# A change to a kernel

A Trainium2 kernel in Tile for eight cores. Each change is traced through the code before it is run; then its result is given, and at the end why.

## The inputs

From the reference program:

~~~python
kernel_name = 'mk_seq_preln_d1_jaxref_r4_ef8656'
~~~

The reference program's inputs, by name, type and shape, before any split over the cores:

~~~text
L0_attn_hidden_states: bfloat16 [1, 2048, 512]
L0_attn_in_proj_w: bfloat16 [512, 2576]
L0_attn_conv_w: bfloat16 [1536, 4]
L0_attn_conv_b: bfloat16 [1536]
L0_attn_dt_bias: bfloat16 [16]
L0_attn_A_log: bfloat16 [16]
L0_attn_D: bfloat16 [16]
L0_attn_norm_w: bfloat16 [1024]
L0_attn_out_proj_w: bfloat16 [1024, 512]
L0_attn_ln1_w: bfloat16 [512]
L0_attn_ln2_w: bfloat16 [512]
L0_attn_gate_w: bfloat16 [512, 2048]
L0_attn_up_w: bfloat16 [512, 2048]
L0_attn_down_w: bfloat16 [2048, 512]
L0_ffn_Wr: bfloat16 [512, 8]
L0_ffn_Wg: bfloat16 [8, 512, 352]
L0_ffn_Wu: bfloat16 [8, 512, 352]
L0_ffn_Wd: bfloat16 [8, 352, 512]
~~~

## The kernel

This version passes the check below.

~~~python
from contextlib import ExitStack
import numpy as np
import ml_dtypes
import concourse.bass as bass
import concourse.tile as tile
from concourse import mybir
from concourse.kernels.custom_comms.operand import DstId, remote_transfer
from concourse.libnrt import (
    PhysicalAddress,
    get_dma_mask_from_physical,
    logical_to_physical_core_id,
)
BF = mybir.dt.bfloat16
F32 = mybir.dt.float32
U32 = mybir.dt.uint32
AF = mybir.ActivationFunctionType
OP = mybir.AluOpType
AX = mybir.AxisListType
P = 128
NCORE = 8
GROUPS = [list(range(8))]
T = 256
D = 512
H = 16
EPS = 1e-5
NSLOT = 64
A = "L0_attn_"
def input_shard_spec():
    return {}
def bc(ap, axis, n):
    ap = ap.unsqueeze(axis)
    shape = list(ap.shape)
    shape[axis] = n
    return ap.to_broadcast(shape)
def to_first(arm):
    rank = arm.logical % NCORE
    def route(r):
        src = logical_to_physical_core_id(arm.logical - rank + r, arm.node_id_4, trn_type="TRN2")
        dst = logical_to_physical_core_id(arm.logical - rank, arm.node_id_4, trn_type="TRN2")
        return dst, get_dma_mask_from_physical(src, dst)
    dst, mask = route(rank)
    total = sum(bin(route(r)[1]).count("1") for r in range(NCORE))
    return rank, dst, mask, total
def kernel(tc, ins, outs):
    nc = tc.nc
    out = outs[0]
    bf16 = ml_dtypes.bfloat16
    ident_np = np.eye(P).astype(bf16)
    tri_np = np.triu(np.ones((P, P), np.float32))
    mneg_np = np.where(np.tril(np.ones((P, P)), -1) > 0, -1e30, 0.0).astype(bf16)
    swap_np = np.roll(np.eye(P), 64, axis=1).astype(bf16)
    sel48_np = np.zeros((P, H), np.float32)
    selc_np = np.zeros((48, 8, 2, 64), np.float32)
    for h in range(H):
        for s in range(3):
            sel48_np[s * H + h, h] = 1.0
            selc_np[s * H + h, h // 2, h % 2, :] = 1.0
    selc_np = selc_np.reshape(48, 1024).astype(bf16)
    const_np = np.concatenate(
        [ident_np, tri_np.view(bf16), mneg_np, swap_np, sel48_np.astype(bf16)], axis=1)
    NC_ = const_np.shape[1]
    const2_np = np.concatenate(
        [np.triu(np.ones((P, P))).astype(bf16),
         np.tile(np.arange(1, 129, dtype=np.float32), (P, 1)).view(bf16)], axis=1)
    core_np = np.zeros((NCORE, 24), np.float32)
    for r in range(NCORE):
        core_np[r, :r] = 1.0
        core_np[r, 8] = 1.0 if r > 0 else 0.0
        core_np[r, 16:24] = np.arange(8)
    const_d = nc.inline_tensor(const_np, name="c_const")
    selc_d = nc.inline_tensor(selc_np, name="c_selc")
    const2_d = nc.inline_tensor(const2_np, name="c_const2")
    core_d = nc.inline_tensor(core_np.astype(bf16), name="c_core")
    with (
        tc.tile_pool(name="wts", bufs=1) as wp,
        tc.tile_pool(name="const", bufs=1) as cp,
        tc.tile_pool(name="act", bufs=1) as ap_,
        tc.tile_pool(name="wk", bufs=2) as wk,
        tc.tile_pool(name="ps", bufs=8, space=bass.MemoryType.PSUM) as pp,
        ExitStack() as ordered,
    ):
        def bank(dt=F32):
            n = 512 if dt == F32 else 1024
            return pp.tile([P, n], dt, name="bank", tag="bank")
        ET = mybir.EngineType
        ordered.enter_context(tc.manual_schedule(engines={ET.PE, ET.DVE, ET.Activation, ET.Pool, ET.SP}))
        pid = nc.sync.partition_id()
        x = ins[A + "hidden_states"][0]
        xt = cp.tile([P, 2, D], BF, name="xt")
        xh = cp.tile([3, D], BF, name="xh")
        rows = cp.tile([1, 72], BF, name="rows")
        const = cp.tile([P, NC_], BF, name="const")
        vrow = cp.tile([16, P], BF, name="vrow")
        vrow2 = cp.tile([12, P], BF, name="vrow2")
        flag = cp.tile([3, 1], BF, name="flag")
        wrow = cp.tile([12, 512], BF, name="wrow")
        selc = cp.tile([48, 1024], BF, name="selc")
        ident = const[:, 0:128]
        tri = const[:, 128:384].bitcast(F32)
        mneg = const[:, 384:512]
        swap = const[:, 512:640]
        sel48 = const[0:48, 640:656]
        nc.scalar.dma_start(out=const[:], in_=const_d[:, :])
        nc.sync.dma_start(
            out=xt[:], in_=x[bass.ds(pid * T, T), :].rearrange("(c p) d -> p c d", p=P))
        nc.sync.dma_start(out=xh[:], in_=x[bass.ds(((pid + 7) % 8) * T + T - 3, 3), :])
        nc.gpsimd.dma_start(out=wrow[:], in_=ins[A + "conv_w"].rearrange("(t p) k -> t (p k)", p=P))
        nc.gpsimd.dma_start(out=vrow[0:4, :], in_=ins[A + "ln1_w"].rearrange("(k p) -> k p", p=P))
        nc.gpsimd.dma_start(out=vrow[4:16, :], in_=ins[A + "conv_b"].rearrange("(t p) -> t p", p=P))
        nc.scalar.dma_start(out=rows[:, 0:16], in_=ins[A + "dt_bias"][:].unsqueeze(0))
        nc.scalar.dma_start(out=rows[:, 16:32], in_=ins[A + "A_log"][:].unsqueeze(0))
        nc.gpsimd.dma_start(out=rows[:, 32:48], in_=ins[A + "D"][:].unsqueeze(0))
        pid_a = nc.scalar.partition_id()
        nc.scalar.dma_start(out=rows[:, 48:72], in_=core_d[bass.ds(pid_a, 1), :])
        nc.scalar.dma_start(out=flag[:], in_=core_d[bass.ds(pid_a, 1), 8:9].to_broadcast([3, 1]))
        win_d = ins[A + "in_proj_w"].rearrange("(k p) n -> p k n", p=P)
        w_in = wp.tile([P, 4, 1552], BF, name="w_in", tag="WA")
        w_z = wp.tile([P, 4, 1024], BF, name="w_z", tag="WB")
        for k in range(2):
            (nc.scalar if k else nc.sync).dma_start(out=w_in[:, 2 * k:2 * k + 2], in_=win_d[:, 2 * k:2 * k + 2, 1024:2576])
        nc.sync.dma_start(out=w_z[:], in_=win_d[:, :, 0:1024])
        nc.sync.dma_start(out=vrow2[0:4, :], in_=ins[A + "ln2_w"].rearrange("(k p) -> k p", p=P))
        nc.sync.dma_start(out=vrow2[4:12, :], in_=ins[A + "norm_w"].rearrange("(k p) -> k p", p=P))
        nc.sync.dma_start(out=selc[:], in_=selc_d[:, :])
        const2 = cp.tile([P, 384], BF, name="const2")
        nc.sync.dma_start(out=const2[:], in_=const2_d[:, :])
        trib = const2[:, 0:128]
        iota1 = const2[:, 128:384].bitcast(F32)
        wo = wp.tile([P, 8, D], BF, name="wo")
        nc.sync.dma_start(out=wo[:], in_=ins[A + "out_proj_w"].rearrange("(k p) n -> p k n", p=P))
        wgate = wp.tile([P, 4, 2048], BF, name="wgate", tag="WG")
        wup = wp.tile([P, 4, 2048], BF, name="wup", tag="WU")
        gd = ins[A + "gate_w"].rearrange("(k p) n -> p k n", p=P)
        ud = ins[A + "up_w"].rearrange("(k p) n -> p k n", p=P)
        def load_ffn(q):
            s = slice(q * 1024, (q + 1) * 1024)
            nc.sync.dma_start(out=wgate[:, :, s], in_=gd[:, :, s])
            nc.sync.dma_start(out=wup[:, :, s], in_=ud[:, :, s])
        load_ffn(0)
        wdown = wp.tile([P, 16, D], BF, name="wdown")
        wr = cp.tile([P, 4, 8], BF, name="wr")
        st = cp.tile([P, 3, 6], F32, name="st")
        mv = cp.tile([P, 3, 2], F32, name="mv")
        mhalf = cp.tile([P, 3], F32, name="mhalf")
        sc1 = cp.tile([P, 3, 3], F32, name="sc1")
        ones_r = cp.tile([1, P], BF, name="ones_r")
        ones_f = cp.tile([P, P], F32, name="ones_f")
        ones_b = cp.tile([P, 1], BF, name="ones_b")
        warm = cp.tile([P, 4], F32, name="warm")
        nc.gpsimd.memset(mhalf[:], -0.5)
        nc.gpsimd.memset(warm[:], 1.0)
        nc.gpsimd.tensor_tensor(out=warm[:, 1:2], in0=warm[:, 0:1], in1=mhalf[:, 0:1], op=OP.pow)
        nc.scalar.activation(out=warm[:, 2:3], in_=warm[:, 0:1], func=AF.Exp)
        nc.gpsimd.memset(ones_f[:], 1.0)
        nc.gpsimd.memset(ones_b[:], 1.0)
        nc.vector.memset(ones_r[:], 1.0)
        lm = cp.tile([P, 16, 8], F32, name="lm")
        nc.vector.memset(lm[:], 0.0)
        def stats(sl, src):
            nc.vector.bn_stats(out=st[sl], in_=src)
        wz = cp.tile([P, 512], BF, name="wz")
        nc.vector.memset(wz[:], 0.0)
        for c in range(2):
            nc.vector.bn_stats(out=st[:, c], in_=xt[:, c])
        for c in range(2):
            nc.vector.bn_aggr(out=mv[:, c], in_=st[:, c])
        nc.vector.tensor_scalar(out=sc1[:, 0:2, 0], in0=mv[:, 0:2, 1], scalar1=1.0 + EPS,
                                scalar2=EPS * EPS, op0=OP.mult, op1=OP.add)
        nc.gpsimd.tensor_tensor(out=sc1[:, 0:2, 0], in0=sc1[:, 0:2, 0], in1=mhalf[:, 0:2], op=OP.pow)
        wbank = bank()
        def warm_pe(n):
            for _ in range(n):
                nc.tensor.matmul(wbank[:], lhsT=wz[:, 0:P], rhs=wz[:], start=True, stop=True, skip_group_check=True)
        warm_pe(8)
        ptv_ = bank(BF)
        nc.tensor.transpose(out=ptv_[:, 0:16], in_=vrow[:], identity=ident[0:16, 0:16])
        for k in range(4):
            nc.tensor.transpose(out=ptv_[:, 16 + 12 * k:28 + 12 * k],
                                in_=wrow[:].rearrange("t (p k) -> t k p", k=4)[:, k], identity=ident[0:12, 0:12])
        vT = cp.tile([P, 64], F32, name="vT")
        nc.scalar.copy(out=vT[:], in_=ptv_[:, 0:64])
        ln1, cbf = vT[:, 0:4], vT[:, 4:16]
        cw = vT[:, 16:64].rearrange("p (k t) -> p k t", k=4)
        diag = ap_.tile([P, 12, 4, P], BF, name="diag", tag="bigA")
        for t in (0, 1):
            for k in range(4):
                nc.scalar.activation(out=diag[:, t, k], in_=ident, func=AF.Copy, scale=cw[:, k, t:t + 1])
        warm_pe(8)
        ht = cp.tile([P, 2, D], BF, name="ht")
        hh = cp.tile([3, D], BF, name="hh")
        xn = cp.tile([P, 2, D], F32, name="xn")
        hT = cp.tile([P, 4, 259], BF, name="hT")
        pts = [bank(BF) for c in range(3)]
        for c in range(2):
            nc.vector.tensor_scalar(out=ht[:, c], in0=xt[:, c], scalar1=mv[:, c, 0:1],
                                    scalar2=sc1[:, c, 0:1], op0=OP.subtract, op1=OP.mult)
            ptv = pts[c][:, 0:512].rearrange("p (k t) -> p k t", k=4)
            for k in range(4):
                nc.tensor.transpose(out=ptv[:, k, :], in_=ht[:, c, k * P:(k + 1) * P], identity=ident)
        prow = bank()
        nc.tensor.matmul(prow[:, 0:72], lhsT=ones_r[:], rhs=rows[:], start=True, stop=True)
        bcr = cp.tile([P, 72], F32, name="bcr")
        nc.scalar.copy(out=bcr[:], in_=prow[:, 0:72])
        dtb, alog, dsk = bcr[:, 0:16], bcr[:, 16:32], bcr[:, 32:48]
        coret, iota = bcr[:, 48:64], bcr[:, 64:72]
        ea = cp.tile([P, H], F32, name="ea")
        nc.scalar.activation(out=ea[:], in_=alog, func=AF.Exp)
        nc.vector.bn_stats(out=st[0:3, 2], in_=xh[:])
        nc.vector.bn_aggr(out=mv[0:3, 2], in_=st[0:3, 2])
        nc.vector.tensor_scalar(out=sc1[0:3, 2, 0:1], in0=mv[0:3, 2, 1:2], scalar1=1.0 + EPS,
                                scalar2=EPS * EPS, op0=OP.mult, op1=OP.add)
        nc.gpsimd.tensor_tensor(out=sc1[0:3, 2, 0:1], in0=sc1[0:3, 2, 0:1], in1=mhalf[0:3, 0:1], op=OP.pow)
        for c in range(2):
            nc.vector.tensor_tensor(out=hT[:, :, 3 + c * P:3 + (c + 1) * P],
                                    in0=pts[c][:, 0:512].rearrange("p (k t) -> p k t", k=4),
                                    in1=bc(ln1, 2, P), op=OP.mult)
        nc.vector.tensor_tensor(out=sc1[0:3, 2, 0:1], in0=sc1[0:3, 2, 0:1], in1=flag[:], op=OP.mult)
        nc.vector.tensor_scalar(out=hh[:], in0=xh[:], scalar1=mv[0:3, 2, 0:1],
                                scalar2=sc1[0:3, 2, 0:1], op0=OP.subtract, op1=OP.mult)
        pthv = pts[2][:, 0:16].rearrange("p (k t) -> p k t", k=4)
        def halo():
            for k in range(4):
                nc.tensor.transpose(out=pthv[:, k, 0:3], in_=hh[:, k * P:(k + 1) * P], identity=ident[0:3, 0:3])
            nc.vector.tensor_tensor(out=hT[:, :, 0:3], in0=pthv[:, :, 0:3], in1=bc(ln1, 2, 3), op=OP.mult)
        recv = ap_.tile([P, 8, 528], BF, name="recv", tag="RA")
        exchange = ExitStack()
        cc = exchange.enter_context(tc.collective(replica_groups=GROUPS, shared_outs=[recv[:]], sems=1))
        for t in range(2, 12):
            nc.gpsimd.tensor_tensor(out=diag[:, t], in0=bc(ident, 1, 4), in1=bc(cw[:, :, t], 2, P), op=OP.mult)
        pdt = bank()
        for c in range(2):
            for k in range(4):
                nc.tensor.matmul(pdt[:, c * H:(c + 1) * H], lhsT=hT[:, k, 3 + c * P:3 + (c + 1) * P],
                                 rhs=w_in[:, k, 1536:1552], start=(k == 0), stop=(k == 3))
        halo()
        dt = cp.tile([P, 2, H], F32, name="dt")
        s_ = [cp.tile([P, 2, H], F32, name=f"sp{i}") for i in range(6)]
        xr, au, u, w1, ln_, dd = s_
        nc.vector.tensor_tensor(out=xr[:], in0=pdt[:, 0:32].rearrange("p (c h) -> p c h", c=2),
                                in1=bc(dtb, 1, 2), op=OP.add)
        nc.vector.scalar_tensor_tensor(out=au[:], in0=xr[:], scalar=-1.0, in1=xr[:], op0=OP.mult, op1=OP.min)
        nc.scalar.activation(out=u[:], in_=au[:], func=AF.Exp)
        nc.vector.tensor_scalar(out=w1[:], in0=u[:], scalar1=2.0, scalar2=None, op0=OP.add)
        nc.vector.reciprocal(out=w1[:], in_=w1[:])
        nc.vector.scalar_tensor_tensor(out=dd[:], in0=u[:], scalar=2.0, in1=w1[:], op0=OP.mult, op1=OP.mult)
        nc.vector.scalar_tensor_tensor(out=w1[:], in0=dd[:], scalar=0.25, in1=dd[:], op0=OP.mult, op1=OP.mult)
        nc.vector.tensor_scalar(out=ln_[:], in0=w1[:], scalar1=1.0 / 13, scalar2=None, op0=OP.mult)
        for n in (11, 9, 7, 5, 3):
            nc.vector.scalar_tensor_tensor(out=ln_[:], in0=ln_[:], scalar=1.0 / n, in1=w1[:], op0=OP.add, op1=OP.mult)
        nc.vector.scalar_tensor_tensor(out=ln_[:], in0=ln_[:], scalar=1.0, in1=dd[:], op0=OP.add, op1=OP.mult)
        nc.vector.scalar_tensor_tensor(out=dt[:], in0=xr[:], scalar=0.0, in1=ln_[:], op0=OP.max, op1=OP.add)
        dA = cp.tile([P, 2, H], F32, name="dA")
        nc.vector.scalar_tensor_tensor(out=dA[:], in0=dt[:], scalar=-1.0, in1=bc(ea[:], 1, 2),
                                       op0=OP.mult, op1=OP.mult)
        pre = ap_.tile([P, 12, 259], BF, name="pre", tag="Q0")
        cact = ap_.tile([P, 12, T], BF, name="cact", tag="Q1")
        def in_proj(t):
            ps = bank()
            for k in range(4):
                nc.tensor.matmul(ps[:, 0:259], lhsT=w_in[:, k, t * P:(t + 1) * P], rhs=hT[:, k, :],
                                 start=(k == 0), stop=(k == 3))
            if t < 6:
                nc.scalar.copy(out=pre[:, t], in_=ps[:, 0:259])
            else:
                nc.vector.tensor_copy(out=pre[:, t], in_=ps[:, 0:259])
        def conv_act(t, pcv):
            nc.scalar.activation(out=cact[:, t], in_=pcv[:, 0:T], func=AF.Silu, bias=cbf[:, t:t + 1])
        def conv(t):
            pcv = bank()
            for k in range(4):
                nc.tensor.matmul(pcv[:, 0:T], lhsT=diag[:, t, k, :], rhs=pre[:, t, k:k + T],
                                 start=(k == 0), stop=(k == 3))
            conv_act(t, pcv)
        in_proj(0)
        in_proj(1)
        in_proj(2)
        conv(0)
        in_proj(3)
        conv(1)
        in_proj(4)
        conv(2)
        conv(3)
        pc = bank()
        dA2 = dA[:].rearrange("p c h -> p (c h)")
        nc.tensor.matmul(pc[:, 0:32], lhsT=tri, rhs=dA2, start=True, stop=True)
        nc.tensor.matmul(pc[:, 32:64], lhsT=ones_f[:], rhs=dA2, start=True, stop=True)
        dac = cp.tile([P, 2, H], F32, name="dac")
        tot = cp.tile([P, 2, H], F32, name="tot")
        nc.vector.tensor_copy(out=dac[:].rearrange("p c h -> p (c h)"), in_=pc[:, 0:32])
        nc.vector.tensor_copy(out=tot[:].rearrange("p c h -> p (c h)"), in_=pc[:, 32:64])
        dif = cp.tile([P, 2, H], F32, name="dif")
        nc.vector.tensor_tensor(out=dif[:], in0=tot[:], in1=dac[:], op=OP.subtract)
        ds = cp.tile([P, 2, H], F32, name="ds")
        nc.scalar.activation(out=ds[:], in_=dif[:], func=AF.Exp)
        dtd = cp.tile([P, 2, H], BF, name="dtd")
        nc.vector.tensor_tensor(out=dtd[:], in0=ds[:], in1=dt[:], op=OP.mult)
        totc = cp.tile([P, 2, 8], F32, name="totc")
        for hf in range(2):
            rs_ = slice(hf * 64, (hf + 1) * 64)
            nc.vector.tensor_copy(
                out=totc[rs_], in_=tot[rs_].rearrange("p c (t f) -> p c t f", f=2)[:, :, :, hf])
        cdec = cp.tile([P, 2, 8], F32, name="cdec")
        nc.scalar.activation(out=cdec[:], in_=totc[:], func=AF.Exp)
        in_proj(5)
        xb_tok = ap_.tile([P, 2, 512], BF, name="xb_tok")
        for c in range(2):
            pt = bank(BF)
            for t in range(4):
                nc.tensor.transpose(out=pt[:, t * P:(t + 1) * P], in_=cact[:, t, c * P:(c + 1) * P],
                                    identity=ident)
            nc.vector.tensor_copy(out=xb_tok[:, c], in_=pt[:, 0:512])
        def heads(tile_, c):
            return tile_[:, c].rearrange("p (g j n) -> p g j n", g=4, j=4)
        def per_head(s, c):
            return bc(s[:, c].rearrange("p (g j) -> p g j", g=4), 3, 64)
        xdtd = ap_.tile([P, 2, 1024], BF, name="xdtd", tag="Q2")
        xdt = ap_.tile([P, 2, 1024], BF, name="xdt", tag="Q3")
        xD = ap_.tile([P, 2, 1024], BF, name="xD", tag="Q4")
        xvs = [bc(xb_tok[:, c, 0:256].rearrange("p (g n) -> p g n", g=4), 2, 4) for c in range(2)]
        for c in range(2):
            eng = nc.gpsimd if c else nc.vector
            eng.tensor_tensor(out=heads(xdtd, c), in0=xvs[c], in1=per_head(dtd, c), op=OP.mult)
        conv(4)
        in_proj(6)
        conv(5)
        in_proj(7)
        pst = []
        for c in range(2):
            ps = bank()
            for g in range(4):
                for hf in range(2):
                    nc.tensor.matmul(
                        ps[hf * 64:(hf + 1) * 64, g * P:(g + 1) * P].rearrange("p (a n) -> p a n", a=2),
                        lhsT=xb_tok[:, c, 256 + g * 64:256 + (g + 1) * 64],
                        rhs=xdtd[:, c, g * 256:(g + 1) * 256].rearrange("p (a f n) -> p a f n", a=2, f=2)[:, :, hf],
                        start=True, stop=True, skip_group_check=True)
            pst.append(ps)
        stA = ap_.tile([P, 8, 64], F32, name="stA", tag="ST")
        send = ap_.tile([P, 528], BF, name="send")
        nc.scalar.copy(out=stA[:].rearrange("p k n -> p (k n)"), in_=pst[0][:])
        stmp = ap_.tile([P, 8, 64], F32, name="stmp", tag="SB")
        nc.vector.tensor_tensor(out=stmp[:], in0=pst[0][:].rearrange("p (k n) -> p k n", k=8),
                                in1=bc(cdec[:, 1], 2, 64), op=OP.mult)
        nc.vector.tensor_tensor(out=send[:, 0:512].rearrange("p (n k) -> p k n", k=8), in0=stmp[:],
                                in1=pst[1][:].rearrange("p (k n) -> p k n", k=8), op=OP.add)
        nc.vector.tensor_tensor(out=send[:, 512:528].bitcast(F32), in0=totc[:, 0], in1=totc[:, 1], op=OP.add)
        zs = ap_.tile([P, 8, T], BF, name="zs", tag="Q5")
        mt = ap_.tile([P, 2, H, P], BF, name="mt", tag="MT")
        ed = ap_.tile([P, 8, T], BF, name="ed", tag="Q2")
        cs = ap_.tile([P, 8, T], BF, name="cs", tag="Q6")
        inc = cc.remote_dma_broadcast_einops(recv[:], send[:], remote_sem=cc.sems[0],
                                             repeat="R p f -> S p R f")
        nc.gpsimd.memset(wgate[:, 0, 1024:1026], 0.0)
        load_ffn(1)
        nc.sync.dma_start(out=wdown[:], in_=ins[A + "down_w"].rearrange("(k p) n -> p k n", p=P))
        nc.sync.dma_start(out=wr[:], in_=ins["L0_ffn_Wr"].rearrange("(k p) e -> p k e", p=P))
        for c in range(2):
            nc.gpsimd.tensor_tensor(out=heads(xD, c), in0=xvs[c],
                                    in1=bc(dsk.rearrange("p (g j) -> p g j", g=4), 3, 64), op=OP.mult)
        for c in range(2):
            nc.gpsimd.tensor_tensor(out=heads(xdt, c), in0=xvs[c], in1=per_head(dt, c), op=OP.mult)
        nc.vector.tensor_scalar(out=sc1[:, 0:2, 1], in0=mv[:, 0:2, 1], scalar1=EPS, scalar2=None, op0=OP.add)
        nc.gpsimd.tensor_tensor(out=sc1[:, 0:2, 1], in0=sc1[:, 0:2, 1], in1=mhalf[:, 0:2], op=OP.pow)
        d3 = cp.tile([P, 2, 3, H], BF, name="d3")
        r1 = cp.tile([P, 2, H], F32, name="r1")
        r2 = cp.tile([P, 2, H], F32, name="r2")
        nc.vector.tensor_copy(out=d3[:, :, 0], in_=dac[:])
        nc.vector.tensor_tensor(out=r1[:], in0=dac[:], in1=d3[:, :, 0], op=OP.subtract)
        nc.vector.tensor_copy(out=d3[:, :, 1], in_=r1[:])
        nc.vector.tensor_tensor(out=r2[:], in0=r1[:], in1=d3[:, :, 1], op=OP.subtract)
        nc.vector.tensor_copy(out=d3[:, :, 2], in_=r2[:])
        pv2 = bank(BF)
        nc.tensor.transpose(out=pv2[:, 0:12], in_=vrow2[:], identity=ident[0:12, 0:12])
        vT2 = cp.tile([P, 12], F32, name="vT2")
        nc.vector.tensor_copy(out=vT2[:], in_=pv2[:, 0:12])
        ln2, nw = vT2[:, 0:4], vT2[:, 4:12]
        conv(6)
        in_proj(8)
        pbs = bank()
        nc.tensor.matmul(pbs[:].rearrange("p (a t) -> p a t", a=2), lhsT=swap, rhs=cact[:, 2:4], start=True,
                         stop=True)
        bsw = cp.tile([P, 2, T], BF, name="bsw")
        nc.vector.tensor_copy(out=bsw[:].rearrange("p a t -> p (a t)"), in_=pbs[:])
        conv(7)
        in_proj(9)
        pd = bank(BF)
        for c in range(2):
            nc.tensor.transpose(out=pd[0:48, c * P:(c + 1) * P],
                                in_=d3[:, c].rearrange("p s h -> p (s h)"), identity=ident)
        dT = cp.tile([48, 2, P], BF, name="dT")
        nc.vector.tensor_copy(out=dT[:].rearrange("p c t -> p (c t)"), in_=pd[0:48, 0:256])
        dTn = cp.tile([48, 2, P], BF, name="dTn")
        nc.scalar.activation(out=dTn[:].rearrange("p c t -> p (c t)"), in_=pd[0:48, 0:256], func=AF.Copy, scale=-1.0)
        conv(8)
        in_proj(10)
        conv(9)
        in_proj(11)
        conv(10)
        conv(11)
        def z_proj(b):
            ps = bank()
            for i in range(2):
                for k in range(4):
                    nc.tensor.matmul(ps[:, i * T:(i + 1) * T],
                                     lhsT=w_z[:, k, (2 * b + i) * P:(2 * b + i + 1) * P],
                                     rhs=hT[:, k, 3:259], start=(k == 0), stop=(k == 3))
            nc.scalar.copy(out=zs[:, 2 * b:2 * b + 2].rearrange("p a t -> p (a t)"), in_=ps[:])
        dbank = {}
        on_pe = [(1, 1), (1, 2), (1, 3)]
        def decay_init(c, un):
            if (c, un) in on_pe:
                return
            gp, hf = un // 2, un % 2
            h0 = 8 * gp + hf
            ps = bank()
            nc.vector.tensor_tensor(out=ps[:].rearrange("p (j q) -> p j q", j=4), in0=bc(mneg, 1, 4),
                                    in1=bc(dac[:, c, h0:h0 + 7:2], 2, P), op=OP.subtract)
            dbank[c, un] = ps
        def decay(c, un):
            gp, hf = un // 2, un % 2
            h0 = 8 * gp + hf
            pe = (c, un) in on_pe
            ps = bank() if pe else dbank.pop((c, un))
            psv = ps[:].rearrange("p (j q) -> p j q", j=4)
            for j in range(4):
                nc.tensor.matmul(psv[:, j], lhsT=bc(sel48[:, h0 + 2 * j], 1, P), rhs=dT[:, c],
                                 start=pe and j == 0, stop=not pe and j == 3, skip_group_check=True)
            if pe:
                nc.tensor.matmul(psv, lhsT=dTn[:, c], rhs=bc(sel48[:, h0:h0 + 7:2], 2, P),
                                 start=False, stop=False, skip_group_check=True)
                nc.tensor.matmul(psv, lhsT=ident, rhs=bc(mneg, 1, 4), start=False, stop=True,
                                 skip_group_check=True)
            lx = wk.tile([P, 512], BF, name="lx", tag="bk", bufs=7)
            nc.scalar.activation(out=lx[:], in_=ps[:], func=AF.Exp)
            pg = bank()
            hs = slice(hf * 64, (hf + 1) * 64)
            for gl in range(2):
                g = 2 * gp + gl
                bt = cact[hs, 2 + gp] if gl == hf else bsw[hs, gp]
                nc.tensor.matmul(pg[:, gl * 256:(gl + 1) * 256].rearrange("p (a q) -> p a q", a=2),
                                 lhsT=bt[:, c * P:(c + 1) * P],
                                 rhs=cact[hs, 4 + 2 * g:6 + 2 * g, c * P:(c + 1) * P], start=True, stop=True,
                                 skip_group_check=True)
            nc.vector.tensor_tensor(out=mt[:, c, 4 * un:4 * un + 4].rearrange("p j q -> p (j q)"),
                                    in0=pg[:], in1=lx[:], op=OP.mult)
        def cscale(b):
            ps = bank()
            for i in range(2):
                t = 2 * b + i
                nc.tensor.matmul(ps[:, i * T:(i + 1) * T], lhsT=selc[:, t * P:(t + 1) * P],
                                 rhs=dT[:].rearrange("p c t -> p (c t)"), start=True, stop=True)
            nc.scalar.activation(out=ed[:, 2 * b:2 * b + 2].rearrange("p a t -> p (a t)"), in_=ps[:], func=AF.Exp)
            nc.gpsimd.tensor_tensor(out=cs[:, 2 * b:2 * b + 2], in0=cact[:, 4 + 2 * b:6 + 2 * b],
                                    in1=ed[:, 2 * b:2 * b + 2], op=OP.mult)
        prev = ap_.tile([P, 2, 8, 64], BF, name="prev")
        wgt = cp.tile([P, 8, 8], BF, name="wgt")
        wex = cp.tile([P, 8, 8], F32, name="wex")
        suf = cp.tile([P, 3, 16, 8], F32, name="suf")
        nc.vector.memset(suf[:], 0.0)
        def weigh():
            nc.vector.tensor_tensor(out=lm[:, 0:8], in0=recv[:, :, 512:528].bitcast(F32),
                                    in1=bc(coret[:, 0:8], 2, 8), op=OP.mult)
            nc.vector.tensor_tensor(out=suf[:, 0, 0:8], in0=lm[:, 1:9], in1=lm[:, 2:10], op=OP.add)
            nc.vector.tensor_tensor(out=suf[:, 1, 0:8], in0=suf[:, 0, 0:8], in1=suf[:, 0, 2:10], op=OP.add)
            nc.vector.tensor_tensor(out=suf[:, 2, 0:8], in0=suf[:, 1, 0:8], in1=suf[:, 1, 4:12], op=OP.add)
            nc.scalar.activation(out=wex[:], in_=suf[:, 2, 0:8], func=AF.Exp)
            nc.vector.tensor_tensor(out=wgt[:], in0=wex[:], in1=bc(coret[:, 0:8], 2, 8), op=OP.mult)
            for j in range(8):
                nc.vector.tensor_tensor(out=recv[:, j, 0:512].rearrange("p (n k) -> p n k", k=8),
                                        in0=recv[:, j, 0:512].rearrange("p (n k) -> p n k", k=8),
                                        in1=bc(wgt[:, j], 1, 64), op=OP.mult)
        def entering():
            pp_ = bank()
            order = range(8)
            for i, j in enumerate(order):
                nc.tensor.matmul(pp_[:], lhsT=ident, rhs=recv[:, j, 0:512], start=(i == 0), stop=(i == 7))
            nc.scalar.copy(out=prev[:, 0], in_=pp_[:].rearrange("p (n k) -> p k n", k=8))
            ptmp = ap_.tile([P, 8, 64], F32, name="ptmp", tag="SB")
            nc.vector.tensor_tensor(out=ptmp[:], in0=pp_[:].rearrange("p (n k) -> p k n", k=8),
                                    in1=bc(cdec[:, 0], 2, 64), op=OP.mult)
            nc.vector.tensor_tensor(out=prev[:, 1], in0=ptmp[:], in1=stA[:], op=OP.add)
        yz = ap_.tile([P, 8, T], BF, name="yz", tag="Q7")
        sq = ap_.tile([P, 8, T], BF, name="sq", tag="SQ")
        ybk = [[None, None], [None, None]]
        def y_diag(c):
            for b in range(2):
                py = bank()
                for i in range(4):
                    k = 4 * b + i
                    nc.tensor.matmul(py[:, i * P:(i + 1) * P], lhsT=xD[:, c, k * P:(k + 1) * P],
                                     rhs=ident, start=(i == 0), stop=False, skip_group_check=True)
                for i in range(4):
                    for f in range(2):
                        h = 8 * b + 2 * i + f
                        nc.tensor.matmul(py[f * 64:(f + 1) * 64, i * P:(i + 1) * P],
                                         lhsT=xdt[:, c, h * 64:(h + 1) * 64], rhs=mt[:, c, 8 * b + 4 * f + i],
                                         start=False, stop=False, skip_group_check=True)
                ybk[c][b] = py
        def y_off(c):
            cc_ = slice(c * P, (c + 1) * P)
            for b in range(2):
                py = ybk[c][b]
                for i in range(4):
                    for f in range(2):
                        t = 4 * b + i
                        fs = slice(f * 64, (f + 1) * 64)
                        nc.tensor.matmul(py[fs, i * P:(i + 1) * P], lhsT=prev[fs, c, t, :],
                                         rhs=cs[fs, t, cc_], start=False, stop=True, skip_group_check=True)
                nc.vector.tensor_tensor(out=yz[:, 4 * b:4 * b + 4, cc_],
                                        in0=py[:].rearrange("p (a t) -> p a t", a=4),
                                        in1=zs[:, 4 * b:4 * b + 4, cc_], op=OP.mult)
                nc.scalar.activation(out=sq[:, 4 * b:4 * b + 4, cc_], in_=yz[:, 4 * b:4 * b + 4, cc_],
                                     func=AF.Square)
        units = [(c, un) for c in range(2) for un in range(4)]
        decay_init(*units[0])
        decay_init(*units[1])
        for i in range(4):
            decay(*units[i])
            decay_init(*units[i + 2])
            cscale(i)
            if i % 2:
                z_proj(i // 2)
        cc.wait_inc(cc.sems[0], inc, acquire=[recv[:]])
        exchange.close()
        for k in range(8):
            nc.gpsimd.tensor_tensor(out=wo[:, k], in0=wo[:, k], in1=nw[:, k:k + 1].to_broadcast([P, D]),
                                    op=OP.mult)
        weigh()
        y_diag(0)
        decay(*units[4])
        z_proj(2)
        decay(*units[5])
        z_proj(3)
        for c in range(2):
            nc.gpsimd.tensor_scalar(out=xn[:, c], in0=xt[:, c], scalar1=mv[:, c, 0:1],
                                    scalar2=sc1[:, c, 1:2], op0=OP.subtract, op1=OP.mult)
        decay(*units[6])
        decay(*units[7])
        entering()
        for b in range(4):
            nc.scalar.activation(out=zs[:, 2 * b:2 * b + 2], in_=zs[:, 2 * b:2 * b + 2], func=AF.Silu)
        h1 = xn
        h2T = cp.tile([P, 2, 4, P], BF, name="h2T")
        xh1 = xn
        def out_proj(c):
            po = bank()
            pss = bank()
            for k in range(8):
                nc.tensor.matmul(po[:], lhsT=yz[:, k, c * P:(c + 1) * P], rhs=wo[:, k],
                                 start=(k == 0), stop=(k == 7))
            for k in range(8):
                nc.tensor.matmul(pss[:, 0:1], lhsT=sq[:, k, c * P:(c + 1) * P], rhs=ones_b[:],
                                 start=(k == 0), stop=(k == 7))
            rs = wk.tile([P, 4], F32, name="rs")
            nc.vector.tensor_scalar(out=rs[:, 0:1], in0=pss[:, 0:1], scalar1=1.0 / 1024, scalar2=EPS,
                                    op0=OP.mult, op1=OP.add)
            nc.gpsimd.tensor_tensor(out=rs[:, 0:1], in0=rs[:, 0:1], in1=mhalf[:, 0:1], op=OP.pow)
            return po, rs
        def norm2(c, po, rs):
            nc.vector.scalar_tensor_tensor(out=h1[:, c], in0=po[:], scalar=rs[:, 0:1], in1=xn[:, c],
                                           op0=OP.mult, op1=OP.add)
            junk = wk.tile([P, D], BF, name="junk", tag="bk", bufs=7)
            nc.scalar.activation(out=junk[:], in_=h1[:, c], func=AF.Square, accum_out=rs[:, 1:2])
            nc.vector.tensor_scalar(out=rs[:, 2:3], in0=rs[:, 1:2], scalar1=1.0 / D, scalar2=EPS,
                                    op0=OP.mult, op1=OP.add)
            nc.gpsimd.tensor_tensor(out=rs[:, 2:3], in0=rs[:, 2:3], in1=mhalf[:, 0:1], op=OP.pow)
            h2 = wk.tile([P, D], BF, name="h2", tag="bk", bufs=7)
            nc.vector.tensor_scalar(out=h2[:], in0=h1[:, c], scalar1=rs[:, 2:3], scalar2=None, op0=OP.mult)
            return h2
        def residual(c):
            nc.gpsimd.tensor_tensor(out=xh1[:, c], in0=h1[:, c], in1=xt[:, c], op=OP.add)
        def transpose_h2(c, h2):
            pt = bank(BF)
            ptv = pt[:, 0:512].rearrange("p (k t) -> p k t", k=4)
            for k in range(4):
                nc.tensor.transpose(out=ptv[:, k, :], in_=h2[:, k * P:(k + 1) * P], identity=ident)
            nc.vector.tensor_tensor(out=h2T[:, c], in0=ptv, in1=bc(ln2, 2, P), op=OP.mult)
        y_off(0)
        y_diag(1)
        po0 = out_proj(0)
        y_off(1)
        h2s = [norm2(0, *po0)]
        po1 = out_proj(1)
        transpose_h2(0, h2s[0])
        fa = ap_.tile([P, 2, 16, P], BF, name="fa", tag="MT")
        def ffn(c, b):
            pg = bank()
            pu = bank()
            for i in range(4):
                for k in range(4):
                    nc.tensor.matmul(pg[:, i * P:(i + 1) * P], lhsT=wgate[:, k, (4 * b + i) * P:(4 * b + i + 1) * P],
                                     rhs=h2T[:, c, k], start=(k == 0), stop=(k == 3))
            sg = wk.tile([P, 512], BF, name="sg", tag="bk", bufs=7)
            nc.scalar.activation(out=sg[:], in_=pg[:], func=AF.Silu)
            for i in range(4):
                for k in range(4):
                    nc.tensor.matmul(pu[:, i * P:(i + 1) * P], lhsT=wup[:, k, (4 * b + i) * P:(4 * b + i + 1) * P],
                                     rhs=h2T[:, c, k], start=(k == 0), stop=(k == 3))
            nc.vector.tensor_tensor(out=fa[:, c, 4 * b:4 * b + 4].rearrange("p f t -> p (f t)"), in0=pu[:],
                                    in1=sg[:], op=OP.mult)
        wg, wu = [], []
        for q in range(4):
            for i, (nm, lst) in enumerate((("Wg", wg), ("Wu", wu))):
                w = ap_.tile([P, 8, 352], BF, name=f"{nm}{q}", tag=f"Q{(0, 2, 3, 4, 1, 6, 5, 7)[2 * q + i]}")
                nc.sync.dma_start(out=w[:], in_=ins["L0_ffn_" + nm][:, q * P:(q + 1) * P, :].rearrange(
                    "e p i -> p e i"))
                lst.append(w)
        wdd = ins["L0_ffn_Wd"]
        wds, wd_ = [], []
        for i, tg in enumerate(("WA", "WB")):
            w = wp.tile([P, 4, 3, D], BF, name=f"wd{i}", tag=tg)
            wd_.append(w)
            for e in range(4):
                nc.sync.dma_start(out=w[:, e, 0:2], in_=wdd[4 * i + e, 0:256, :].rearrange("(k p) n -> p k n", p=P))
            nc.sync.dma_start(out=w[32:128, :, 2], in_=wdd[4 * i:4 * i + 4, 256:352, :].rearrange("e p n -> p e n"))
            wds += [w[:, e] for e in range(4)]
        x2 = xn
        xnT = cp.tile([P, 2, 4, P], BF, name="xnT")
        cT = cp.tile([8, 2, P], BF, name="cT")
        x2 = xn
        xnT = cp.tile([P, 2, 4, P], BF, name="xnT")
        S = ap_.tile([P, 2, 8, NSLOT], BF, name="S", tag="SB")
        STt = ap_.tile([P, 2, 4, P], BF, name="STt", tag="ST")
        xg = ap_.tile([P, 2, 4, 512], BF, name="xg", tag="bigA")
        posm = cp.tile([P, 2, 8], F32, name="posm")
        cmb = cp.tile([P, 2, 8], BF, name="cmb")
        sel = cp.tile([P, 2, 8], BF, name="sel")
        xn2s = {}
        def down(c):
            pdn = bank()
            for k in range(16):
                nc.tensor.matmul(pdn[:], lhsT=fa[:, c, k], rhs=wdown[:, k], start=(k == 0), stop=(k == 15))
            nc.vector.tensor_tensor(out=x2[:, c], in0=pdn[:], in1=xh1[:, c], op=OP.add)
            s6 = wk.tile([P, 6], F32, name="s6")
            m2 = wk.tile([P, 4], F32, name="m2")
            nc.vector.bn_stats(out=s6[:], in_=x2[:, c])
            nc.vector.bn_aggr(out=m2[:, 0:2], in_=s6[:])
            nc.vector.tensor_scalar(out=m2[:, 2:3], in0=m2[:, 1:2], scalar1=EPS, scalar2=None, op0=OP.add)
            nc.gpsimd.tensor_tensor(out=m2[:, 2:3], in0=m2[:, 2:3], in1=mhalf[:, 0:1], op=OP.pow)
            xn2s[c] = xn2 = cp.tile([P, D], BF, name=f"xn2{c}")
            nc.vector.tensor_scalar(out=xn2[:], in0=x2[:, c], scalar1=m2[:, 0:1], scalar2=m2[:, 2:3],
                                    op0=OP.subtract, op1=OP.mult)
        def transpose_x2(c):
            xn2 = xn2s[c]
            pt = bank(BF)
            ptv = pt[:, 0:512].rearrange("p (k t) -> p k t", k=4)
            for k in range(4):
                nc.tensor.transpose(out=ptv[:, k, :], in_=xn2[:, k * P:(k + 1) * P], identity=ident)
            nc.vector.tensor_copy(out=xnT[:, c], in_=ptv)
        def route(c):
            pr_ = bank()
            for k in range(4):
                nc.tensor.matmul(pr_[:, 0:8], lhsT=xnT[:, c, k], rhs=wr[:, k], start=(k == 0), stop=(k == 3))
            lg = wk.tile([P, 8], F32, name="lg")
            top = wk.tile([P, 8], F32, name="top")
            idx = wk.tile([P, 8], U32, name="idx")
            idf = wk.tile([P, 2], F32, name="idf")
            pb = wk.tile([P, 4], F32, name="pb")
            oh = wk.tile([P, 2, 8], F32, name="oh")
            nc.vector.tensor_copy(out=lg[:], in_=pr_[:, 0:8])
            nc.vector.max(out=top[:], in_=lg[:])
            nc.vector.max_index(out=idx[:], in_max=top[:], in_values=lg[:])
            nc.vector.tensor_copy(out=idf[:], in_=idx[:, 0:2])
            nc.vector.tensor_tensor(out=pb[:, 0:1], in0=top[:, 1:2], in1=top[:, 0:1], op=OP.subtract)
            nc.scalar.activation(out=pb[:, 1:2], in_=pb[:, 0:1], func=AF.Tanh, scale=0.5)
            nc.vector.tensor_scalar(out=pb[:, 2:3], in0=pb[:, 1:2], scalar1=-0.5, scalar2=0.5, op0=OP.mult,
                                    op1=OP.add)
            nc.vector.tensor_scalar(out=pb[:, 3:4], in0=pb[:, 1:2], scalar1=0.5, scalar2=0.5, op0=OP.mult,
                                    op1=OP.add)
            for i in range(2):
                nc.vector.tensor_scalar(out=oh[:, i], in0=iota, scalar1=idf[:, i:i + 1],
                                        scalar2=pb[:, 2 + i:3 + i], op0=OP.is_equal, op1=OP.mult)
            nc.vector.tensor_tensor(out=cmb[:, c], in0=oh[:, 0], in1=oh[:, 1], op=OP.add)
            nc.vector.tensor_scalar(out=sel[:, c], in0=cmb[:, c], scalar1=0.0, scalar2=None, op0=OP.is_gt)
        def place(c):
            pos = bank()
            nc.tensor.matmul(pos[:, 0:8], lhsT=trib, rhs=sel[:, c], start=True, stop=True)
            nc.vector.tensor_tensor(out=posm[:, c], in0=pos[:, 0:8], in1=sel[:, c], op=OP.mult)
        def select(c, rnd):
            lo = rnd * NSLOT
            nc.vector.tensor_tensor(out=S[:, c], in0=bc(iota1[:, lo:lo + NSLOT], 1, 8), in1=bc(posm[:, c], 2, NSLOT),
                                    op=OP.is_equal)
        def gather(c):
            for k in range(4):
                ps = bank()
                nc.tensor.matmul(ps[:], lhsT=xn2s[c][:, k * P:(k + 1) * P],
                                 rhs=S[:, c].rearrange("p e s -> p (e s)"), start=True, stop=True)
                if k % 2:
                    nc.scalar.copy(out=xg[:, c, k], in_=ps[:])
                else:
                    nc.vector.tensor_copy(out=xg[:, c, k], in_=ps[:])
        def weight(c):
            sw = wk.tile([P, 8, NSLOT], BF, name="sw", tag="bk", bufs=7)
            nc.vector.tensor_tensor(out=sw[:], in0=S[:, c], in1=bc(cmb[:, c], 2, NSLOT), op=OP.mult)
            return sw
        def weight_t(c, sw):
            pt = bank(BF)
            swf = sw[:].rearrange("p e s -> p (e s)")
            for q in range(4):
                nc.tensor.transpose(out=pt[:, q * P:(q + 1) * P], in_=swf[:, q * P:(q + 1) * P], identity=ident)
            nc.vector.tensor_copy(out=STt[:, c].rearrange("p q t -> p (q t)"), in_=pt[:, 0:512])
        moe_sb = wp.tile([P, 2, 7, 512], BF, name="moe_sb", tag="WG")
        hs = [moe_sb[:, c, 0:3].rearrange("p a b -> p (a b)").rearrange("p (e i s) -> p e i s", e=8, i=3)
              for c in range(2)]
        ysb = [moe_sb[:, c, 3:7] for c in range(2)]
        def expert_up(c, q):
            pg = bank()
            pu = bank()
            for ps, w in ((pg, wg), (pu, wu)):
                for e2 in range(2):
                    e = 2 * q + e2
                    for i in range(3):
                        o = (3 * e2 + i) * NSLOT
                        i0 = (0, 128, 224)[i]
                        for k in range(4):
                            nc.tensor.matmul(ps[:, o:o + NSLOT], lhsT=w[k][:, e, i0:i0 + P],
                                             rhs=xg[:, c, k, e * NSLOT:(e + 1) * NSLOT],
                                             start=(k == 0), stop=(k == 3))
            n = 6 * NSLOT
            sg = wk.tile([P, 512], BF, name="sg", tag="bk", bufs=7)
            nc.scalar.activation(out=sg[:, 0:n], in_=pg[:, 0:n], func=AF.Silu)
            nc.vector.tensor_tensor(out=hs[c][:, 2 * q:2 * q + 2].rearrange("p e i s -> p (e i s)"), in0=pu[:, 0:n],
                                    in1=sg[:, 0:n], op=OP.mult)
        def expert_down(c, q):
            py = bank()
            for i in range(3):
                for e2 in range(2):
                    e = 2 * q + e2
                    nc.tensor.matmul(py[e2 * 64:(e2 + 1) * 64, :], lhsT=hs[c][:, e, i], rhs=wds[e][:, i],
                                     start=(i == 0), stop=(i == 2), skip_group_check=True)
            if q % 2:
                nc.vector.tensor_copy(out=ysb[c][:, q], in_=py[:])
            else:
                nc.scalar.copy(out=ysb[c][:, q], in_=py[:])
        def scatter(c):
            pf = bank()
            for q in range(4):
                nc.tensor.matmul(pf[:], lhsT=STt[:, c, q], rhs=ysb[c][:, q], start=(q == 0), stop=(q == 3))
            return pf
        every = [ap_.tile([P, 8, D], BF, name="every0", tag="MT"), wp.tile([P, 8, D], BF, name="every1", tag="WU")]
        gathering = ExitStack()
        def send_out(c):
            for arm in tc.SwitchCoreId([ET.Pool], n=256):
                rank, dst, mask, total = to_first(arm)
                pa = PhysicalAddress.from_phys(dst)
                gc.remote_dma_fused([remote_transfer(
                    dst_ids=[DstId(rid=pa.rid, pnc=pa.pnc)], dma_engine_mask=mask, remote_sem=gc.sems[c].sem,
                    src=fin[:, c], dst=every[c][:, rank])])
                if rank == 0:
                    gc.wait_inc(gc.sems[c], total, acquire=[every[c][:]])
            nc.sync.dma_start(out=out[0].rearrange("(r c p) d -> c p r d", r=8, c=2)[c], in_=every[c][:])
        fin = ap_.tile([P, 2, D], BF, name="fin", tag="RA")
        h2s.append(norm2(1, *po1))
        ffn(0, 0)
        ffn(0, 1)
        transpose_h2(1, h2s[1])
        residual(0)
        residual(1)
        ffn(0, 2)
        ffn(0, 3)
        for w in wd_:
            nc.vector.memset(w[0:32, :, 2], 0.0)
        down(0)
        ffn(1, 0)
        transpose_x2(0)
        ffn(1, 1)
        route(0)
        ffn(1, 2)
        place(0)
        select(0, 0)
        ffn(1, 3)
        gather(0)
        sw = weight(0)
        down(1)
        weight_t(0, sw)
        expert_up(0, 0)
        for c in range(2):
            nc.gpsimd.memset(every[c][:], 0.0)
        gc = gathering.enter_context(
            tc.collective(replica_groups=GROUPS, shared_outs=[every[0][:], every[1][:]], sems=2))
        expert_up(0, 1)
        transpose_x2(1)
        expert_down(0, 0)
        expert_up(0, 2)
        route(1)
        expert_down(0, 1)
        expert_up(0, 3)
        place(1)
        select(1, 0)
        expert_down(0, 2)
        gather(1)
        sw = weight(1)
        expert_down(0, 3)
        pf0 = scatter(0)
        weight_t(1, sw)
        nc.vector.tensor_tensor(out=fin[:, 0], in0=pf0[:], in1=x2[:, 0], op=OP.add)
        send_out(0)
        expert_up(1, 0)
        expert_up(1, 1)
        expert_down(1, 0)
        expert_up(1, 2)
        expert_down(1, 1)
        expert_up(1, 3)
        expert_down(1, 2)
        expert_down(1, 3)
        pf1 = scatter(1)
        nc.vector.tensor_tensor(out=fin[:, 1], in0=pf1[:], in1=x2[:, 1], op=OP.add)
        send_out(1)
        gathering.close()
~~~

## The check

Each version is built for the chip and then run in the instruction-level simulator with its race detector on. The run must end, and the outputs must be finite and agree with the reference within bounds. A version can fail by a data race, a semaphore race, a deadlock, NaN or inf, wrong values, a read of memory that it has not written, or a refusal by the build. The simulator fills memory that was never written with NaN and refuses most reads of bytes that still belong to an earlier tile. Tile gives a tile its slot at its first write; tiles of one tag take their slots in the order in which the code first writes them, while other ready work may be reordered; a deadlock over slots is found when the kernel is built.

## Change 1, to the kernel above

~~~diff
--- before.py
+++ after.py
@@ -676,34 +676,34 @@
             pos = bank()
             nc.tensor.matmul(pos[:, 0:8], lhsT=trib, rhs=sel[:, c], start=True, stop=True)
             nc.vector.tensor_tensor(out=posm[:, c], in0=pos[:, 0:8], in1=sel[:, c], op=OP.mult)
-        def select(c, rnd):
+        def select(c, b, rnd):
             lo = rnd * NSLOT
-            nc.vector.tensor_tensor(out=S[:, c], in0=bc(iota1[:, lo:lo + NSLOT], 1, 8), in1=bc(posm[:, c], 2, NSLOT),
+            nc.vector.tensor_tensor(out=S[:, b], in0=bc(iota1[:, lo:lo + NSLOT], 1, 8), in1=bc(posm[:, c], 2, NSLOT),
                                     op=OP.is_equal)
-        def gather(c):
+        def gather(c, b):
             for k in range(4):
                 ps = bank()
                 nc.tensor.matmul(ps[:], lhsT=xn2s[c][:, k * P:(k + 1) * P],
-                                 rhs=S[:, c].rearrange("p e s -> p (e s)"), start=True, stop=True)
+                                 rhs=S[:, b].rearrange("p e s -> p (e s)"), start=True, stop=True)
                 if k % 2:
-                    nc.scalar.copy(out=xg[:, c, k], in_=ps[:])
+                    nc.scalar.copy(out=xg[:, b, k], in_=ps[:])
                 else:
-                    nc.vector.tensor_copy(out=xg[:, c, k], in_=ps[:])
-        def weight(c):
+                    nc.vector.tensor_copy(out=xg[:, b, k], in_=ps[:])
+        def weight(c, b):
             sw = wk.tile([P, 8, NSLOT], BF, name="sw", tag="bk", bufs=7)
-            nc.vector.tensor_tensor(out=sw[:], in0=S[:, c], in1=bc(cmb[:, c], 2, NSLOT), op=OP.mult)
+            nc.vector.tensor_tensor(out=sw[:], in0=S[:, b], in1=bc(cmb[:, c], 2, NSLOT), op=OP.mult)
             return sw
-        def weight_t(c, sw):
+        def weight_t(b, sw):
             pt = bank(BF)
             swf = sw[:].rearrange("p e s -> p (e s)")
             for q in range(4):
                 nc.tensor.transpose(out=pt[:, q * P:(q + 1) * P], in_=swf[:, q * P:(q + 1) * P], identity=ident)
-            nc.vector.tensor_copy(out=STt[:, c].rearrange("p q t -> p (q t)"), in_=pt[:, 0:512])
+            nc.vector.tensor_copy(out=STt[:, b].rearrange("p q t -> p (q t)"), in_=pt[:, 0:512])
         moe_sb = wp.tile([P, 2, 7, 512], BF, name="moe_sb", tag="WG")
         hs = [moe_sb[:, c, 0:3].rearrange("p a b -> p (a b)").rearrange("p (e i s) -> p e i s", e=8, i=3)
               for c in range(2)]
         ysb = [moe_sb[:, c, 3:7] for c in range(2)]
-        def expert_up(c, q):
+        def expert_up(b, q):
             pg = bank()
             pu = bank()
             for ps, w in ((pg, wg), (pu, wu)):
@@ -714,29 +714,50 @@
                         i0 = (0, 128, 224)[i]
                         for k in range(4):
                             nc.tensor.matmul(ps[:, o:o + NSLOT], lhsT=w[k][:, e, i0:i0 + P],
-                                             rhs=xg[:, c, k, e * NSLOT:(e + 1) * NSLOT],
+                                             rhs=xg[:, b, k, e * NSLOT:(e + 1) * NSLOT],
                                              start=(k == 0), stop=(k == 3))
             n = 6 * NSLOT
             sg = wk.tile([P, 512], BF, name="sg", tag="bk", bufs=7)
             nc.scalar.activation(out=sg[:, 0:n], in_=pg[:, 0:n], func=AF.Silu)
-            nc.vector.tensor_tensor(out=hs[c][:, 2 * q:2 * q + 2].rearrange("p e i s -> p (e i s)"), in0=pu[:, 0:n],
+            nc.vector.tensor_tensor(out=hs[b][:, 2 * q:2 * q + 2].rearrange("p e i s -> p (e i s)"), in0=pu[:, 0:n],
                                     in1=sg[:, 0:n], op=OP.mult)
-        def expert_down(c, q):
+        def expert_down(b, q):
             py = bank()
             for i in range(3):
                 for e2 in range(2):
                     e = 2 * q + e2
-                    nc.tensor.matmul(py[e2 * 64:(e2 + 1) * 64, :], lhsT=hs[c][:, e, i], rhs=wds[e][:, i],
+                    nc.tensor.matmul(py[e2 * 64:(e2 + 1) * 64, :], lhsT=hs[b][:, e, i], rhs=wds[e][:, i],
                                      start=(i == 0), stop=(i == 2), skip_group_check=True)
             if q % 2:
-                nc.vector.tensor_copy(out=ysb[c][:, q], in_=py[:])
+                nc.vector.tensor_copy(out=ysb[b][:, q], in_=py[:])
             else:
-                nc.scalar.copy(out=ysb[c][:, q], in_=py[:])
-        def scatter(c):
+                nc.scalar.copy(out=ysb[b][:, q], in_=py[:])
+        def scatter(b):
             pf = bank()
             for q in range(4):
-                nc.tensor.matmul(pf[:], lhsT=STt[:, c, q], rhs=ysb[c][:, q], start=(q == 0), stop=(q == 3))
+                nc.tensor.matmul(pf[:], lhsT=STt[:, b, q], rhs=ysb[b][:, q], start=(q == 0), stop=(q == 3))
             return pf
+        def overflowing():
+            cnt = bank()
+            nc.tensor.matmul(cnt[0:1, 0:16], lhsT=ones_b[:], rhs=sel[:].rearrange("p c e -> p (c e)"), start=True,
+                             stop=True)
+            over = cp.tile([1, 2], F32, name="over")
+            overi = cp.tile([1, 1], mybir.dt.int32, name="overi")
+            nc.vector.tensor_reduce(out=over[:, 0:1], in_=cnt[0:1, 0:16], axis=AX.X, op=OP.max)
+            nc.vector.tensor_scalar(out=overi[:], in0=over[:, 0:1], scalar1=float(NSLOT), scalar2=None, op0=OP.is_gt)
+            return overi
+        def second_round(c):
+            select(c, 0, 1)
+            gather(c, 0)
+            sw = weight(c, 0)
+            weight_t(0, sw)
+            for q in range(4):
+                expert_up(0, q)
+            for q in range(4):
+                expert_down(0, q)
+            pf = scatter(0)
+            total = x2[:, 1] if c else fin[:, 0]
+            nc.vector.tensor_tensor(out=total, in0=pf[:], in1=total, op=OP.add)
         every = [ap_.tile([P, 8, D], BF, name="every0", tag="MT"), wp.tile([P, 8, D], BF, name="every1", tag="WU")]
         gathering = ExitStack()
         def send_out(c):
@@ -767,10 +788,10 @@
         route(0)
         ffn(1, 2)
         place(0)
-        select(0, 0)
+        select(0, 0, 0)
         ffn(1, 3)
-        gather(0)
-        sw = weight(0)
+        gather(0, 0)
+        sw = weight(0, 0)
         down(1)
         weight_t(0, sw)
         expert_up(0, 0)
@@ -786,17 +807,22 @@
         expert_down(0, 1)
         expert_up(0, 3)
         place(1)
-        select(1, 0)
+        select(1, 1, 0)
+        overi = overflowing()
         expert_down(0, 2)
-        gather(1)
-        sw = weight(1)
+        gather(1, 1)
+        sw = weight(1, 1)
         expert_down(0, 3)
         pf0 = scatter(0)
         weight_t(1, sw)
-        nc.vector.tensor_tensor(out=fin[:, 0], in0=pf0[:], in1=x2[:, 0], op=OP.add)
-        send_out(0)
         expert_up(1, 0)
         expert_up(1, 1)
+        nc.vector.tensor_tensor(out=fin[:, 0], in0=pf0[:], in1=x2[:, 0], op=OP.add)
+        over = nc.values_load(overi[0:1, 0:1], engines=[ET.PE, ET.DVE, ET.Activation], min_val=0, max_val=1)
+        with tc.If(over > 0):
+            for c in range(2):
+                second_round(c)
+        send_out(0)
         expert_down(1, 0)
         expert_up(1, 2)
         expert_down(1, 1)
~~~

### Trace

1. The diff, hunk by hunk.
 - `select(c, b, rnd)`, `gather(c, b)`, `weight(c, b)`, `weight_t(b, sw)`: token chunk `c` is separated from buffer index `b` on `S`, `xg`, `STt`.
 - `expert_up`, `expert_down`, `scatter`: `c` becomes `b` on `xg`, `hs`, `ysb`, `STt`.
 - New `overflowing()`: one bank `cnt`, tiles `over` [1,2] F32 and `overi` [1,1] int32 in `cp`.
 - New `second_round(c)`: round 1 through buffer 0, added into `fin[:, 0]` or `x2[:, 1]`.
 - Call sites: `select(0, 0, 0)`, `gather(0, 0)`, `weight(0, 0)`, then `select(1, 1, 0)`, `overi = overflowing()`, `gather(1, 1)`, `weight(1, 1)`.
 - The `fin[:, 0]` add moves after `expert_up(1, 1)`; then `values_load`, `tc.If(over > 0)` and `send_out(0)`.

2. Argument renaming. Does any call keep an old signature? First-round calls are `select(0, 0, 0)`, `gather(0, 0)`, `weight(0, 0)`, `weight_t(0, sw)`, `expert_up(0, q)`, `scatter(0)`, and for chunk 1 `select(1, 1, 0)`, `gather(1, 1)`, `weight(1, 1)`, `weight_t(1, sw)`. In each, b equals c and rnd is 0, so every first-round index equals the old one. No two-argument `select` remains. Closed.

3. Operands of `overflowing`. The matmul has `lhsT=ones_b[:]`, [128,1] BF, and `rhs` = `sel` as [128,16] BF; the output is `cnt[0:1, 0:16]`, 64 bytes of one bank, with start and stop. Contraction over 128 partitions counts tokens per (chunk, expert), exactly in fp32. `ones_b` was set by `nc.gpsimd.memset(ones_b[:], 1.0)`. `sel[:, 0]` comes from `route(0)` and `sel[:, 1]` from `route(1)`, both earlier in code order. No unwritten column is read.
 The reduce takes one PSUM input on VectorE and writes fp32 to SBUF. The `is_gt` against 64.0 writes 1.0 or 0.0 converted to int32, inside `min_val=0, max_val=1`. `over[:, 1:2]` is never written, but only `over[:, 0:1]` is read. All legal.

4. Space. Two tiny tiles could matter if SBUF is nearly full, so the sum is made in bytes per partition, padded to 32.
 - `wts`: WA 12416, WB 12288, wo 8192, WG 16384, WU 16384, wdown 16384: 82048.
 - `act`: bigA 12288, RA 8448, Q0 6240, Q1 6144, Q2 to Q7 6×5632 = 33792, xb_tok 2048, ST 2048, SB 2048, send 1056, MT 8192, prev 2048, SQ 4096: 88448.
 - `wk`: bk 7×1024 = 7168, small tags 640: 7808.
 - `const`: through `wz` 11584; vT, ht, hh, xn, hT, bcr bring 21376; through `bsw`, `dT`, `dTn` 25728; `wgt`, `wex`, `suf` 27648; `h2T`, `xnT`, `cT` 32256; `posm`, `cmb`, `sel` 32384; two `xn2` 34432.
 Total 212736. The Trainium skill (SBUF) gives about 208 KiB usable, 212992 bytes. The new tiles add 2×32 = 64, giving 212800, with almost nothing left. It fits, narrowly.

5. Order around the moved add. Does holding `pf0` longer jam the eight banks? PE order is `scatter(0)` (pf0), `weight_t(1)` (pt), then `pg`, `pu` twice: six banks. DVE order is the `STt[:, 1]` copy, two `hs[1]` products, then the `fin[:, 0]` add. Each product needs only `pu` and ACT's `sg`; neither waits for `pf0` to be released. No cycle. `cnt` is freed by the reduce, which follows `select(1, 1, 0)` on DVE and waits only for its matmul. In between, `expert_down(0, 2)` takes another bank and is evacuated by ACT. Closed.

6. The branch condition. `nc.values_load(overi[0:1, 0:1], engines=[ET.PE, ET.DVE, ET.Activation], ...)` reads what DVE wrote. Is any engine used in the body without having the value? The body uses DVE in `select`, `weight` and the final add; PE and DVE/ACT in `gather`; PE and DVE in `weight_t`; PE, ACT and DVE in `expert_up`; PE with ACT/DVE in `expert_down`; PE in `scatter`. There is no Pool instruction and no DMA. The three listed engines cover the body. The loads need a wait on DVE, a tracked read of a tile that Tile inserts. `overi` is never rewritten.

7. Data inside the branch. Round 1 uses `lo = 64`, so `iota1[:, 64:128]` holds 65..128, within the 128 values of `const2[:, 128:384]` seen as F32. `posm` cannot exceed 128, so no third round is needed.
 For c=0, buffer 0 is overwritten: `S[:, 0]`, `xg[:, 0]`, `STt[:, 0]`, `hs[0]`, `ysb[0]`. Their last first-round readers are `weight(0, 0)`, `expert_up(0, 3)`, `expert_down(0, 3)` and `scatter(0)`, all before the branch in code.
 Chunk 1's first round lives in buffer 1, partly finished (`hs[1]` for q = 0, 1), and is untouched. For c=1 buffer 0 is reused with `xn2s[1]`, `posm[:, 1]`, `cmb[:, 1]`, all written before the branch. All correct.

8. Sums. For c=0, `fin[:, 0]` already holds pf0 plus `x2[:, 0]`, and the branch adds to it before `send_out(0)`. For c=1 it adds to `x2[:, 1]`, and later `fin[:, 1] = pf1 + x2[:, 1]` includes that. `xn2s[1]` was derived from `x2[:, 1]` earlier in `down(1)`, so changing it does no harm. When the branch is skipped, both sums equal the old ones.

9. Slots in the branch. Could a tile opened inside stay live past it? Every `bank()` there is read inside: `gather` banks by copies, `pt` by the `STt` copy, `pg`/`pu` by `sg` and the product, `py` by the copy, `pf` by the add. `sw` and `sg` take `bk` slots, seven of them, and are consumed inside. At entry only evacuated banks remain: `pf0`, `pt` and four from `expert_up(1, ·)`, all with readers already issued. No slot cycle.

10. Exit of the branch. Pool's `send_out(0)` reads `fin[:, 0]`, which DVE writes conditionally. Is that ordered on both paths? Tile schedules the `If` as one unit and generates the semaphores; the Pool read depends on that unit and on the add before it. The Trainium skill does not say how skipped increments are made up; the printed lines hold no hand-written semaphore across the branch. The only hand-made ones, `gc.sems[c]`, are touched in `send_out`, outside the branch and the same on every core. Cores that take different paths only arrive later. Ordered by Tile, as far as shown.

11. Weighing. Legality, space, slots, indices and sums all close. The riskiest new access is the conditional write of `fin[:, 0]` followed by Pool's remote send; it is closed by `send_out(0)` standing after the `with tc.If(over > 0)` block on a tracked tile. What remains is the thin space margin and the branch under manual scheduling. The forecast is a pass.

Verdict before the run: it passes the check (chance of passing: 77 in 100).

### Result

The version passed the check.

## Why change 1 passed

A near version deadlocked:

~~~text
concourse.bass_interp.DeadlockException: Deadlock detected!
Tile bank_1789 (needed by I-1787, BassTileConditionalBlock from kernel.py::820) is waiting for a slot of tag 'bank' (without tag= or offset=, a tile's tag is its name) of pool 'ps' (bufs=8); only 1 of that tag's slots is held (by bank_1658), but this control-flow block can't start until as many are free as its body uses.
If the tiles on a line above must be live at the same time, raise bufs= for their tag or give some of them another tag.
Core 0, ins I-2330, InstTensorTensor from kernel.py::823 deadlocked waiting for instruction I-2058, InstTensorTensor from kernel.py::759 to complete in instruction I-2330
[cut]
~~~

From that version to this one:

~~~diff
--- before.py
+++ after.py
@@ -757,5 +757,6 @@
                 expert_down(0, q)
             pf = scatter(0)
-            nc.vector.tensor_tensor(out=x2[:, c], in0=pf[:], in1=x2[:, c], op=OP.add)
+            total = x2[:, 1] if c else fin[:, 0]
+            nc.vector.tensor_tensor(out=total, in0=pf[:], in1=total, op=OP.add)
         every = [ap_.tile([P, 8, D], BF, name="every0", tag="MT"), wp.tile([P, 8, D], BF, name="every1", tag="WU")]
         gathering = ExitStack()
@@ -817,9 +818,9 @@
         expert_up(1, 0)
         expert_up(1, 1)
+        nc.vector.tensor_tensor(out=fin[:, 0], in0=pf0[:], in1=x2[:, 0], op=OP.add)
         over = nc.values_load(overi[0:1, 0:1], engines=[ET.PE, ET.DVE, ET.Activation], min_val=0, max_val=1)
         with tc.If(over > 0):
             for c in range(2):
                 second_round(c)
-        nc.vector.tensor_tensor(out=fin[:, 0], in0=pf0[:], in1=x2[:, 0], op=OP.add)
         send_out(0)
         expert_down(1, 0)
~~~

The weakest point is the bank count at the entry of `with tc.If(over > 0):`. The rule comes from the near version's message: a control-flow block "can't start until as many are free as its body uses". Each `second_round` opens 18 banks (4 gather, 1 `weight_t`, 8 up, 4 down, 1 scatter). With `bufs=8`, one held bank was enough to stop the block, so by the message it wanted all eight.

In the near version `pf0` was read only after the block, by `nc.vector.tensor_tensor(out=fin[:, 0], in0=pf0[:], in1=x2[:, 0], op=OP.add)`. That add also read the `x2[:, 0]` that the body wrote. The block therefore waited for a bank whose release waited for the block. The message names `bank_1658` as held and I-2330 waiting for I-2058. By their positions these are the later `fin` add and the body's add; that `bank_1658` is `pf0` follows by elimination, since no other bank opened before the block has a reader after it.

Here the add stands before `values_load`, so `pf0` is read and released before entry. The move alone would lose chunk 0's overflow, since `fin[:, 0]` is already formed. `total = x2[:, 1] if c else fin[:, 0]` keeps it: chunk 0 adds into `fin`, chunk 1 into `x2`, which the later `fin[:, 1]` add reads.

On a chip. No chip run of this version is shown, and a pass in the simulator leaves that open.

The trace in hindsight. The forecast was right. Step 9 decided it: it lists `pf0` among "only evacuated banks" at entry, which is what saves the block, and step 8 closes the sums. Step 10 errs in an aside: `gc.sems[c]` are not the only hand-made semaphores, since `cc.sems[0]` is one too, and their use is not the same on every core, since `gc.wait_inc` stands only under `if rank == 0`. `cc` is closed before the branch and `send_out` stands outside it, so the verdict does not change. The other steps hold. The space total of step 4 recounts to 212736, leaving almost nothing after the two tiles. The reasons are incomplete, however. Step 9 asks whether a tile opened inside stays live outside and lists the banks at entry, but lacks the rule that the block's banks must be free before it starts. Step 11 ranks the send of `fin[:, 0]` as riskiest instead. Step 10 rests on Tile's unprinted handling of a skipped branch; the pass settles that the check accepts the path taken, while nothing printed shows which path that was.

To carry over. When a conditional block that uses all of a tag's slots is added to a Tile kernel, check that every tile of that tag opened before it and not used in it has its last reader before the block, or at least one that does not wait for the block. If an accumulation is moved ahead for this, check that the block's additions go to the new sum.
